# A change to a kernel

A Trainium2 kernel in Tile for eight cores. Each change is traced through the code before it is run; then its result is given, and at the end why.

## The inputs

From the reference program:

~~~python
kernel_name = 'mk_prb_d2_jaxref_r4_18b752'
~~~

The reference program's inputs, by name, type and shape, before any split over the cores:

~~~text
L0_attn_x: bfloat16 [8, 512, 256]
L0_attn_W_DKV: bfloat16 [256, 64]
L0_attn_W_UK: bfloat16 [64, 256]
L0_attn_W_UV: bfloat16 [64, 256]
L0_attn_W_UQ: bfloat16 [256, 256]
L0_attn_W_O: bfloat16 [256, 256]
L0_ffn_w1_w: bfloat16 [1024, 256]
L0_ffn_w1_s: bfloat16 [1024]
L0_ffn_w2_w: bfloat16 [1024, 256]
L0_ffn_w2_s: bfloat16 [1024]
L0_ffn_h1_w: bfloat16 [1024, 1024]
L0_ffn_h1_s: bfloat16 [1024]
L0_ffn_h2_w: bfloat16 [1024, 1024]
L0_ffn_h2_s: bfloat16 [1024]
L0_ffn_w3_w: bfloat16 [256, 1024]
L0_ffn_w3_s: bfloat16 [256]
L1_attn_Wqkv: bfloat16 [768, 256]
L1_attn_Wout: bfloat16 [256, 256]
L1_attn_Wpos: bfloat16 [16, 4]
L1_attn_coeffs: bfloat16 [4, 101]
L1_ffn_controller: bfloat16 [256, 16, 4]
L1_ffn_f1: bfloat16 [256, 16, 4, 64]
L1_ffn_f2: bfloat16 [16, 4, 64, 256]
L1_ffn_bias: bfloat16 [16, 4, 64]
~~~

## The kernel

This version passes the check below.

~~~python
import numpy as np
import ml_dtypes
import concourse.bass as bass
import concourse.tile as tile
from concourse import mybir
from concourse.replica_groups import get_cc_xor_peer_info
BF = mybir.dt.bfloat16
F32 = mybir.dt.float32
I32 = mybir.dt.int32
A = mybir.ActivationFunctionType
OP = mybir.AluOpType
AX = mybir.AxisListType
_SHIFT = 20.0
_SUM_MIN = 1e-25
_SUM_MAX = 1e30
_BIAS_MAX = 15.0
_BATCH = ("core_a", "core_b", "hbm")
def input_shard_spec():
    return {"L0_attn_x": (_BATCH, None, None)}
def _const_bf16():
    c = np.zeros((128, 128 + 128 + 1024 + 32), np.float32)
    p = np.arange(128)
    c[:, 0:128] = np.eye(128)
    c[:, 128:256] = (np.arange(128)[None, :] >= p[:, None])
    u = np.abs(np.arange(1024) - 511).astype(np.float32)
    idx = np.round((u / np.float32(511)) * np.float32(127))
    idx = np.clip(idx, 0, 127)
    c[:, 256:288] = (p[:, None] // 16 == np.arange(32)[None, :])
    c[:, 288:1312] = np.maximum(idx[None, :] - p[:, None], 0) * (p[:, None] < 101)
    return c.astype(ml_dtypes.bfloat16)
def _const_f32():
    p = np.arange(128)
    c = np.zeros((128, 18), np.float32)
    c[:, 0] = (p // 16) % 2 == 0
    c[:, 1] = (p // 16) % 2 == 1
    c[:, 2:18] = np.linspace(0.0, 1e-6, 16, dtype=np.float32)[None, :]
    return c
def kernel(tc: tile.TileContext, ins: dict, outs: list) -> None:
    nc = tc.nc
    out = outs[0]
    cb_d = nc.inline_tensor(_const_bf16(), name="cb_const")
    cf_d = nc.inline_tensor(_const_f32(), name="cf_const")
    b_scr = nc.dram_tensor("b_scr", [16, 1024], F32)
    e_scr = nc.dram_tensor("e_scr", [16, 1024], BF)
    i_scr = nc.dram_tensor("i_scr", [32, 64, 256], BF)
    with (
        tc.sbuf_pool(name="wts", bufs=1) as wp,
        tc.sbuf_pool(name="act", bufs=1) as ap,
        tc.sbuf_pool(name="rot", bufs=4) as rp,
        tc.psum_pool(name="psc", bufs=2) as psc,
        tc.psum_pool(name="pctx", bufs=1) as pctx,
        tc.psum_pool(name="pmm", bufs=3) as pmm,
    ):
        with tc.block(schedule_with_timeline_sim=True):
            def load2(name, d, cols, eng=nc.sync):
                t = wp.tile([128, 2, cols], BF, name=name)
                eng.dma_start(t[:], d.rearrange("(a p) c -> p a c", p=128))
                return t
            def loadT(name, d, rows_, cols):
                t = wp.tile([128, cols // 128, rows_], BF, name=name)
                nc.sync.dma_start_transpose(t[:], d)
                return t
            warm = rp.tile([128, 512], BF, name="warm", tag="P", bufs=6)
            nc.vector.memset(warm[:], 0.0)
            wps = pmm.tile([128, 512], F32, name="mm", tag="mm")
            for _ in range(19):
                nc.tensor.matmul(wps[:], warm[:, 0:128], warm[:], start=True, stop=True)
            x_sb = ap.tile([128, 4, 256], BF, name="x_sb")
            nc.sync.dma_start(x_sb[:], ins["L0_attn_x"][:, :, :].rearrange("o (t p) d -> p (o t) d", p=128))
            ca = wp.tile([128, 288], BF, name="ca")
            nc.scalar.dma_start(ca[:], cb_d[:, 0:288])
            ident, causal, blk = ca[:, 0:128], ca[:, 128:256], ca[:, 256:288]
            cf = wp.tile([128, 18], F32, name="cf")
            nc.scalar.dma_start(cf[:], cf_d[:, :])
            maskE, maskO = cf[:, 0:1], cf[:, 1:2]
            wdkv = load2("wdkv", ins["L0_attn_W_DKV"][:, :], 64, nc.scalar)
            wuq = load2("wuq", ins["L0_attn_W_UQ"][:, :], 256, nc.scalar)
            wuk = wp.tile([64, 256], BF, name="wuk")
            nc.scalar.dma_start(wuk[:], ins["L0_attn_W_UK"][:, :])
            wuv = wp.tile([64, 256], BF, name="wuv")
            nc.scalar.dma_start(wuv[:], ins["L0_attn_W_UV"][:, :])
            w1T = loadT("w1T", ins["L0_ffn_w1_w"][:, :], 1024, 256)
            w2T = loadT("w2T", ins["L0_ffn_w2_w"][:, :], 1024, 256)
            rows = wp.tile([64, 128], BF, name="rows")
            for i, k in enumerate(("L0_ffn_w1_s", "L0_ffn_w2_s", "L0_ffn_h1_s", "L0_ffn_h2_s")):
                nc.gpsimd.dma_start(rows[8 * i : 8 * i + 8, :], ins[k][:].rearrange("(m p) -> m p", p=128))
            nc.gpsimd.dma_start(
                rows[32:64, :], ins["L1_ffn_bias"][:, :, :].rearrange("e s f -> (e s f)").rearrange("(m p) -> m p", p=128)
            )
            coef = wp.tile([4, 101], BF, name="coef")
            nc.gpsimd.dma_start(coef[:], ins["L1_attn_coeffs"][:, :])
            wposT = wp.tile([4, 16], BF, name="wposT")
            nc.gpsimd.dma_start(wposT[:], ins["L1_attn_Wpos"][:, :].rearrange("h f -> f h"), allow_slow_non_contiguous=True)
            w3s = wp.tile([128, 256], BF, name="w3s")
            nc.gpsimd.dma_start(w3s[:], ins["L0_ffn_w3_s"][:].partition_broadcast(128))
            h1T = loadT("h1T", ins["L0_ffn_h1_w"][:, :], 1024, 1024)
            cm = wp.tile([128, 1024], BF, name="cm")
            nc.sync.dma_start(cm[:], cb_d[:, 288:1312])
            h2T = loadT("h2T", ins["L0_ffn_h2_w"][:, :], 1024, 1024)
            w3T = loadT("w3T", ins["L0_ffn_w3_w"][:, :], 256, 1024)
            wo = load2("wo", ins["L0_attn_W_O"][:, :], 256)
            wqkvT = loadT("wqkvT", ins["L1_attn_Wqkv"][:, :], 768, 256)
            woutT = loadT("woutT", ins["L1_attn_Wout"][:, :], 256, 256)
            ctrl = wp.tile([128, 2, 2, 64], BF, name="ctrl")
            for i in range(2):
                nc.sync.dma_start(
                    ctrl[:, :, i, :], ins["L1_ffn_controller"][:, :, :].rearrange("d e s -> d (e s)").rearrange("(a p) c -> p a c", p=128)
                )
            def mmt(shape, dt=F32):
                return pmm.tile(shape, dt, name="mm", tag="mm")
            nh = ap.tile([128, 4], F32, name="nh")
            nc.gpsimd.memset(nh[:], -0.5)
            def transpose4(src, dst, flipped=None):
                for c in range(2):
                    ps = mmt([128, 512], BF)
                    for t in range(4):
                        nc.tensor.transpose(ps[:, 128 * t : 128 * t + 128], src[:, t, 128 * c : 128 * c + 128], ident)
                    nc.vector.tensor_copy(dst[:, c, :], ps[:])
                    if flipped is not None:
                        nc.vector.tensor_copy(
                            flipped[:, c, :].rearrange("p (t k) -> p t k", t=4),
                            ps[:].rearrange("p (t k) -> p t k", t=4)[:, :, ::-1],
                        )
            rec = ap.tile([128, 128], F32, name="rec")
            cnt = ap.tile([128, 2], BF, name="cnt")
            def count_safe(layer):
                r = rec[:, 64 * layer : 64 * layer + 64]
                ok = rp.tile([128, 64], F32, name="ok", tag="ok", bufs=2)
                nc.vector.tensor_scalar(ok[:], r, 1.0 / _SUM_MAX, None, OP.is_ge)
                nc.vector.scalar_tensor_tensor(
                    ok[:], r, 1.0 / _SUM_MIN, ok[:], OP.is_le, OP.mult, accum_out=cnt[:, layer : layer + 1]
                )
            def unsafe_flag():
                ps = mmt([1, 1])
                nc.tensor.matmul(ps[:], cnt[:, 0:1], ones[:], start=True, stop=False)
                nc.tensor.matmul(ps[:], b_ok[:], ones[0:16, :], start=False, stop=False)
                nc.tensor.matmul(ps[:], cnt[:, 1:2], ones[:], start=False, stop=True)
                flag = ap.tile([1, 1], I32, name="flag")
                nc.vector.tensor_scalar(flag[:], ps[:], 2 * 8192 + 16 - 0.5, None, OP.is_lt)
                return flag
            def safe_attention(qT, keys, v_sb, ctx, causal_layer):
                band = wp.tile([128, 896], F32, name="band", tag="w1T")
                if causal_layer:
                    nc.gpsimd.memset(band[:, 0:384], 0.0)
                    nc.gpsimd.memset(band[:, 384:896], -1e30)
                    nc.vector.tensor_tensor(band[:, 384:512], causal, ident, OP.subtract)
                    nc.vector.tensor_scalar(band[:, 384:512], band[:, 384:512], -1e30, None, OP.mult)
                with tc.For_i(0, 4, 1) as qt:
                    qx = rp.tile([128, 2, 128], BF, name="qx", tag="t2", bufs=2)
                    nc.vector.tensor_copy(qx[:], qT[:, :, bass.ds(qt * 128, 128)])
                    for h in range(16):
                        c = h // 8
                        rows_, kx = keys(h)
                        if not causal_layer:
                            band = wp.tile([128, 896], F32, name="band", tag="w1T")
                            nc.sync.dma_start(band[:], bass.AP(b_scr, 1024 * h, [[1, 128], [1, 896]]))
                        sps = psc.tile([128, 2, 512], F32, name="sps", tag="sps")
                        nc.tensor.matmul(sps[:, 0, :], qx[rows_, c, :], kx, start=True, stop=True)
                        lgt = rp.tile([128, 512], F32, name="lgt", tag="th", bufs=2)
                        if causal_layer:
                            nc.vector.scalar_tensor_tensor(
                                lgt[:], sps[:, 0, :], 0.25, band[:, bass.ds(384 - qt * 128, 512)], OP.mult, OP.add
                            )
                        else:
                            for kt in range(4):
                                k_ = slice(128 * kt, 128 * kt + 128)
                                nc.vector.scalar_tensor_tensor(
                                    lgt[:, k_], sps[:, 0, k_], 0.25, band[:, bass.ds(384 - 128 * kt + qt * 128, 128)], OP.mult, OP.add
                                )
                        st = rp.tile([128, 4], F32, name="sst", tag="sst")
                        nc.vector.tensor_reduce(st[:, 0:1], lgt[:], AX.X, OP.max)
                        nc.vector.tensor_scalar(st[:, 1:2], st[:, 0:1], -1.0, None, OP.mult)
                        P = rp.tile([128, 512], BF, name="P", tag="P", bufs=6)
                        nc.scalar.activation(P[:], lgt[:], A.Exp, bias=st[:, 1:2], accum_out=st[:, 2:3])
                        nc.vector.reciprocal(st[:, 3:4], st[:, 2:3])
                        tps = mmt([128, 512], BF)
                        for kt in range(4):
                            nc.tensor.transpose(tps[:, 128 * kt : 128 * kt + 128], P[:, 128 * kt : 128 * kt + 128], ident)
                        PT = rp.tile([128, 512], BF, name="PT", tag="P", bufs=6)
                        nc.vector.tensor_copy(PT[:], tps[:])
                        ops = mmt([128, 16])
                        for kt in range(4):
                            nc.tensor.matmul(
                                ops[:], PT[:, 128 * kt : 128 * kt + 128], v_sb[:, kt, h, 0:16], start=kt == 0, stop=kt == 3
                            )
                        nc.vector.tensor_scalar(
                            ctx[:, bass.ds(qt, 1), 16 * h : 16 * h + 16].rearrange("p a d -> p (a d)"), ops[:], st[:, 3:4], None, OP.mult
                        )
            eps = wp.tile([128, 1], F32, name="eps")
            nc.gpsimd.memset(eps[:], 1e-5)
            shift = wp.tile([128, 1], F32, name="shift")
            nc.gpsimd.memset(shift[:], -_SHIFT)
            ones = wp.tile([128, 1], BF, name="ones")
            nc.gpsimd.memset(ones[:], 1.0)
            blkf = ap.tile([128, 8], F32, name="blkf")
            nc.vector.tensor_copy(blkf[:], blk[:, 0:8])
            sc = wp.tile([128, 64], F32, name="sc")
            ps = mmt([128, 64], BF)
            nc.tensor.transpose(ps[:], rows[:], ident[0:64, 0:64])
            nc.vector.tensor_copy(sc[:], ps[:])
            w1h = wp.tile([128, 8], F32, name="w1h")
            nc.vector.tensor_scalar(w1h[:], sc[:, 0:8], 0.5, None, OP.mult)
            s12 = wp.tile([128, 8], F32, name="s12")
            nc.vector.tensor_tensor(s12[:], w1h[:], sc[:, 8:16], OP.mult)
            h1s, h2s, ebias = sc[:, 16:24], sc[:, 24:32], sc[:, 32:64]
            xn0 = ap.tile([128, 4, 256], BF, name="xn0")
            xn0T = ap.tile([128, 2, 512], BF, name="xn0T")
            st0 = ap.tile([128, 4, 6], F32, name="st0")
            mv0 = ap.tile([128, 4, 2], F32, name="mv0")
            rs0 = ap.tile([128, 4], F32, name="rs0")
            for i in range(2):
                for t in (2 * i, 2 * i + 1):
                    nc.vector.bn_stats(st0[:, t, :], x_sb[:, t, :])
                    nc.vector.bn_aggr(mv0[:, t, :], st0[:, t, :])
                pair = rs0[:, 2 * i : 2 * i + 2]
                nc.scalar.activation(pair, mv0[:, 2 * i : 2 * i + 2, 1], A.Sqrt, bias=eps[:])
                nc.vector.reciprocal(pair, pair)
                for t, eng in ((2 * i, nc.vector), (2 * i + 1, nc.gpsimd)):
                    eng.tensor_scalar(xn0[:, t, :], x_sb[:, t, :], mv0[:, t, 0:1], rs0[:, t : t + 1], OP.subtract, OP.mult)
                tp = mmt([128, 2, 256], BF)
                for c in range(2):
                    for t in range(2):
                        nc.tensor.transpose(tp[:, c, 128 * t : 128 * t + 128], xn0[:, 2 * i + t, 128 * c : 128 * c + 128], ident)
                cp = nc.scalar.copy if i else nc.vector.tensor_copy
                cp(xn0T[:, :, 256 * i : 256 * i + 256], tp[:])
            qT = ap.tile([128, 2, 512], BF, name="qT", bufs=2)
            kE = ap.tile([128, 2, 512], BF, name="kE")
            kO = ap.tile([128, 2, 512], BF, name="kO")
            v_sb = ap.tile([128, 4, 16, 17], BF, name="v_sb", bufs=2)
            nc.gpsimd.memset(v_sb[:, :, :, 16:17], 1.0)
            ckvT = ap.tile([64, 512], BF, name="ckvT")
            ps = mmt([64, 512])
            for a in range(2):
                nc.tensor.matmul(ps[:], wdkv[:, a, :], xn0T[:, a, :], start=a == 0, stop=a == 1)
            nc.vector.tensor_copy(ckvT[:], ps[:])
            def qk0(c):
                ps = mmt([128, 512])
                for a in range(2):
                    nc.tensor.matmul(ps[:], wuq[:, a, 128 * c : 128 * c + 128], xn0T[:, a, :], start=a == 0, stop=a == 1)
                nc.scalar.copy(qT[:, c, :], ps[:])
                ps = mmt([128, 512])
                nc.tensor.matmul(ps[:], wuk[:, 128 * c : 128 * c + 128], ckvT[:], start=True, stop=True)
                nc.scalar.activation(kE[:, c, :], ps[:], A.Copy, scale=maskE)
                nc.vector.tensor_scalar(kO[:, c, :], ps[:], maskO, None, OP.mult)
            qk0(0)
            for t in range(2):
                ps = mmt([128, 2, 256])
                for i in range(2):
                    tt = 2 * t + i
                    nc.tensor.matmul(ps[:, i, :], ckvT[:, 128 * tt : 128 * tt + 128], wuv[:], start=True, stop=True)
                nc.vector.tensor_copy(v_sb[:, 2 * t : 2 * t + 2, :, 0:16], ps[:].rearrange("p t (h d) -> p t h d", h=16))
            ctx = ap.tile([128, 4, 256], BF, name="ctx", bufs=2)
            def score(dst, qT, kx, rows_, c, kt, q0, W):
                nc.tensor.matmul(
                    dst, kx[rows_, c, 128 * kt : 128 * kt + 128], qT[rows_, c, q0 : q0 + W], start=True, stop=True
                )
            def keys0(h):
                r = 32 * (h % 8 // 2)
                return slice(r, r + 32), (kO if h % 2 else kE)[r : r + 32, h // 8, :]
            def pv(cps, P, v_sb, kt, q0, heads, g, qts, first, last):
                for n, i in enumerate(heads):
                    for qt in qts:
                        nc.tensor.matmul(
                            cps[:, qt, i, :],
                            P(n)[:, 128 * qt - q0 : 128 * qt - q0 + 128],
                            v_sb[:, kt, 4 * g + i, :],
                            start=first and n == 0 and qt == qts[0],
                            stop=last and n == len(heads) - 1 and qt == qts[-1],
                            skip_group_check=True,
                        )
            def scores4(qT, kE, kO, g, kt, q0, W):
                sps = psc.tile([128, 2, 2, 256], F32, name="sps", tag="sps")
                for par, kx in enumerate((kE, kO)):
                    for j in range(2):
                        r = 64 * (g % 2) + 32 * j
                        score(sps[:, j, par, 0:W], qT, kx, slice(r, r + 32), g // 2, kt, q0, W)
                P = rp.tile([128, 2, 2, 256], BF, name="P", tag="P", bufs=6)
                e = nc.scalar.activation(P[:, :, :, 0:W], sps[:, :, :, 0:W], A.Exp, bias=shift[:], scale=0.25)
                return P, e
            def scores2(qT, kx, g, kt, q0, W):
                sps = psc.tile([128, 2, 512], F32, name="sps", tag="sps")
                for j in range(2):
                    r = 64 * (g % 2) + 32 * j
                    score(sps[:, j, 0:W], qT, kx, slice(r, r + 32), g // 2, kt, q0, W)
                P = rp.tile([128, 2, 512], BF, name="P", tag="P", bufs=6)
                e = nc.scalar.activation(P[:, :, 0:W], sps[:, :, 0:W], A.Exp, bias=shift[:], scale=0.25)
                return P, e
            def behind(ins, other):
                tc.add_manual_dep(
                    ins.ins,
                    other.ins.name,
                    mybir.DependencyInfo(mybir.DependencyClass.NoSync, mybir.DependencyReason.DATA),
                    reason="order on the engine",
                )
            def finish_group(cps, g, rec, ctx):
                rg = rec[:, 16 * g : 16 * g + 16].rearrange("p (t r) -> p t r", t=4)
                nc.vector.reciprocal(rg, cps[:, :, :, 16])
                nc.vector.tensor_tensor(
                    ctx[:, :, 64 * g : 64 * g + 64].rearrange("p t (r d) -> p t r d", r=4),
                    cps[:, :, :, 0:16],
                    rg.unsqueeze(3).to_broadcast([128, 4, 4, 16]),
                    OP.mult,
                )
            state = {}
            def l0_front(g, kt):
                W = 512 - 128 * kt
                q0 = 128 * kt
                out_ = []
                if W <= 256:
                    P, e = scores4(qT, kE, kO, g, kt, q0, W)
                    diag = P[:, :, :, 0:128].rearrange("p j k q -> p (j k) q")
                    nc.vector.tensor_tensor(diag, diag, causal.unsqueeze(1).to_broadcast([128, 4, 128]), OP.mult)
                    out_.append((lambda n: P[:, n // 2, n % 2, :], range(4)))
                else:
                    for par, kx in enumerate((kE, kO)):
                        P, e = scores2(qT, kx, g, kt, q0, W)
                        diag = P[:, :, 0:128]
                        nc.vector.tensor_tensor(diag, diag, causal.unsqueeze(1).to_broadcast([128, 2, 128]), OP.mult)
                        out_.append((lambda n, P=P: P[:, n, :], (par, 2 + par)))
                state["exp"] = e
                return out_
            def l0_back(g, kt, parts):
                if kt == 0:
                    state["cps"] = pctx.tile([128, 4, 4, 17], F32, name="cps", tag="cps")
                for n, (P, heads) in enumerate(parts):
                    pv(state["cps"], P, v_sb, kt, 128 * kt, heads, g, range(kt, 4), kt == 0 and n == 0, kt == 3)
                if kt == 3:
                    finish_group(state["cps"], g, rec[:, 0:64], ctx)
            hT = ap.tile([128, 8, 512], BF, name="hT")
            u1 = ap.tile([128, 8, 512], BF, name="u1")
            g1 = u1
            g2 = ap.tile([128, 8, 512], BF, name="g2", tag="hT")
            def ffn_in(m):
                if m % 2:
                    pair = psc.tile([128, 2, 512], F32, name="sps", tag="sps")
                    pa, pb = pair[:, 0, :], pair[:, 1, :]
                else:
                    pa, pb = mmt([128, 512])[:], mmt([128, 512])[:]
                for w, p_ in ((w1T, pa), (w2T, pb)):
                    for a in range(2):
                        nc.tensor.matmul(p_, w[:, a, 128 * m : 128 * m + 128], xn0T[:, a, :], start=a == 0, stop=a == 1)
                th = rp.tile([128, 512], F32, name="th", tag="th", bufs=2)
                nc.scalar.activation(th[:], pa, A.Tanh, scale=w1h[:, m : m + 1])
                t2 = rp.tile([128, 512], F32, name="t2", tag="t2", bufs=2)
                nc.vector.scalar_tensor_tensor(t2[:], th[:], 1.0, pa, OP.add, OP.mult)
                nc.vector.scalar_tensor_tensor(hT[:, m, :], pb, s12[:, m : m + 1], t2[:], OP.mult, OP.mult)
            def ffn_h1(m):
                ps = mmt([128, 512])
                for a in range(8):
                    nc.tensor.matmul(ps[:], h1T[:, a, 128 * m : 128 * m + 128], hT[:, a, :], start=a == 0, stop=a == 7)
                nc.vector.tensor_scalar(u1[:, m, :], ps[:], h1s[:, m : m + 1], None, OP.mult)
            b_ok = wp.tile([16, 1], BF, name="b_ok")
            E = wp.tile([128, 16, 896], BF, name="E")
            At = wp.tile([101, 16], BF, name="At")
            e_sb = ap.tile([16, 1024], BF, name="e_sb", tag="xn1F")
            def bias_rows(i):
                psb = mmt([16, 512])
                nc.tensor.matmul(psb[:], At[:], cm[0:101, 512 * i : 512 * i + 512], start=True, stop=True)
                return psb
            def position_bias():
                psA = mmt([101, 16])
                nc.tensor.matmul(psA[:], coef[:], wposT[:], start=True, stop=True)
                nc.vector.tensor_scalar(At[:], psA[:], 1.0 / 127.0, None, OP.mult)
                lim = wp.tile([16, 2], F32, name="lim")
                for i in range(2):
                    ps = bias_rows(i)
                    e_ = e_sb[:, 512 * i : 512 * i + 512]
                    nc.vector.tensor_reduce(lim[:, i : i + 1], ps[:], AX.X, OP.max, apply_absolute_value=True)
                    nc.scalar.activation(e_, ps[:], A.Exp)
                nc.vector.tensor_scalar(lim[:, 1:2], lim[:, 1:2], _BIAS_MAX, None, OP.is_le)
                nc.vector.scalar_tensor_tensor(b_ok[:], lim[:, 0:1], _BIAS_MAX, lim[:, 1:2], OP.is_le, OP.mult)
                nc.sync.dma_start(e_scr[:, :], e_sb[:])
                nc.sync.dma_start(E[:], bass.AP(e_scr, 0, [[1, 128], [1024, 16], [1, 896]]))
            def store_bias():
                b_sb = ap.tile([16, 1024], F32, name="b_sb", tag="x1")
                for i in range(2):
                    nc.vector.tensor_copy(b_sb[:, 512 * i : 512 * i + 512], bias_rows(i)[:])
                nc.sync.dma_start(b_scr[:, :], b_sb[:])
            def load_f1(tag):
                t = wp.tile([128, 2, 4096], BF, name="f1", tag=tag)
                nc.sync.dma_start(
                    t[:], ins["L1_ffn_f1"][:, :, :, :].rearrange("d e s f -> d (e s f)").rearrange("(a p) c -> p a c", p=128)
                )
                return t
            f2 = wp.tile([128, 32, 256], BF, name="f2")
            nc.sync.dma_start(
                f2[:], ins["L1_ffn_f2"][:, :, :, :].rearrange("e s f d -> (e s f) d").rearrange("(a p) d -> p a d", p=128)
            )
            w3x = w3T
            nc.gpsimd.tensor_tensor(w3x[:], w3T[:], w3s[:].unsqueeze(1).to_broadcast([128, 8, 256]), OP.mult)
            quads = [(g, kt) for g in range(4) for kt in range(4)]
            parts = {}
            for m in range(8):
                ffn_in(m)
                if m == 1:
                    parts[0] = l0_front(*quads[0])
                if m == 3:
                    qk0(1)
                if m == 5:
                    parts[1] = l0_front(*quads[1])
                    l0_back(*quads[0], parts[0])
            for i in range(2, 17):
                if i < 16:
                    parts[i] = l0_front(*quads[i])
                l0_back(*quads[i - 1], parts[i - 1])
                if i >= 4 and i % 2 == 0:
                    ffn_h1(i // 2 - 2)
                if i == 4:
                    position_bias()
            ffn_h1(7)
            for m in range(4):
                gelu = nc.scalar.activation(g1[:, 2 * m : 2 * m + 2, :], u1[:, 2 * m : 2 * m + 2, :], A.Gelu)
                behind(gelu, state["exp"])
            count_safe(0)
            def turn_ctx(ctx):
                ctxT = ap.tile([128, 2, 512], BF, name="ctxT")
                transpose4(ctx, ctxT)
                return ctxT
            def ffn_h2(hf, ms):
                cols = slice(256 * hf, 256 * hf + 256)
                for m in ms:
                    ps = mmt([128, 256])
                    for a in range(8):
                        nc.tensor.matmul(ps[:], h2T[:, a, 128 * m : 128 * m + 128], g1[:, a, cols], start=a == 0, stop=a == 7)
                    state["gelu"] = nc.scalar.activation(g2[:, m, cols], ps[:], A.Gelu, scale=h2s[:, m : m + 1])
            class Layer1:
                def __init__(self, ctxT):
                    self.ctxT = ctxT
                    self.x1 = ap.tile([128, 4, 256], F32, name="x1")
                    self.xn1 = ap.tile([128, 4, 256], BF, name="xn1")
                    self.xn1T = ap.tile([128, 2, 512], BF, name="xn1T", tag="xn0T")
                    self.xn1F = ap.tile([128, 2, 512], BF, name="xn1F", tag="xn1F")
                    self.st = ap.tile([128, 4, 6], F32, name="st1")
                    self.mv = ap.tile([128, 4, 2], F32, name="mv1")
                    self.rs = ap.tile([128, 4], F32, name="rs1")
                    self.qT = ap.tile([128, 2, 512], BF, name="qT", bufs=2)
                    self.kM = ap.tile([128, 8, 2, 512], BF, name="kM")
                    self.v = ap.tile([128, 4, 16, 17], BF, name="v_sb", bufs=2)
                    nc.gpsimd.memset(self.v[:, :, :, 16:17], 1.0)
                    self.ctx = ap.tile([128, 4, 256], BF, name="ctx", bufs=2)
                    self.lg = ap.tile([128, 32, 16], F32, name="lg")
                    self.mx = ap.tile([128, 32], F32, name="mx")
                    self.perm = ap.tile([128, 512], BF, name="perm")
                    self.permT = ap.tile([128, 4, 64], BF, name="permT")
                    self.R = wp.tile([128, 4, 8, 64], BF, name="R", tag="w1T")
                    self.S = wp.tile([128, 4, 4, 128], BF, name="S", tag="w2T")
                    nc.gpsimd.memset(self.S[:], 0.0)
                    self.selT = None
                def norm(self, hf):
                    x1, xn1, st, mv, rs = self.x1, self.xn1, self.st, self.mv, self.rs
                    for i in range(2):
                        t = 2 * hf + i
                        ts_ = slice(128 * t, 128 * t + 128)
                        ps = mmt([128, 256])
                        for c in range(2):
                            nc.tensor.matmul(ps[:], self.ctxT[:, c, ts_], wo[:, c, :], start=c == 0, stop=False)
                        for a in range(8):
                            nc.tensor.matmul(ps[:], g2[:, a, ts_], w3x[:, a, :], start=False, stop=a == 7)
                        nc.vector.tensor_tensor(x1[:, t, :], ps[:], x_sb[:, t, :], OP.add)
                        nc.vector.bn_stats(st[:, t, :], x1[:, t, :])
                        nc.vector.bn_aggr(mv[:, t, :], st[:, t, :])
                        nc.vector.tensor_scalar(rs[:, t : t + 1], mv[:, t, 1:2], 1e-5, None, OP.add)
                        nc.gpsimd.tensor_tensor(rs[:, t : t + 1], rs[:, t : t + 1], nh[:, 0:1], OP.pow)
                        nc.vector.tensor_scalar(
                            xn1[:, t, :], x1[:, t, :], mv[:, t, 0:1], rs[:, t : t + 1], OP.subtract, OP.mult
                        )
                def turn(self, hf):
                    for i in range(2):
                        t = 2 * hf + i
                        ts_ = slice(128 * t, 128 * t + 128)
                        tp = mmt([128, 2, 128], BF)
                        for c in range(2):
                            nc.tensor.transpose(tp[:, c, :], self.xn1[:, t, 128 * c : 128 * c + 128], ident)
                        nc.scalar.copy(self.xn1T[:, :, ts_], tp[:])
                        nc.vector.tensor_copy(self.xn1F[:, :, ts_], tp[:, :, ::-1])
                def keys(self, h):
                    return slice(0, 128), self.kM[:, h % 8, h // 8, :]
                def qkv(self, hf):
                    cols = slice(256 * hf, 256 * hf + 256)
                    for c in range(2):
                        ps = mmt([128, 2, 256])
                        for which in (1, 0):
                            o = 256 * which + 128 * c
                            for a in range(2):
                                nc.tensor.matmul(
                                    ps[:, which, :],
                                    wqkvT[:, a, o : o + 128],
                                    self.xn1T[:, a, cols],
                                    start=a == 0,
                                    stop=a == 1,
                                )
                        kT = rp.tile([128, 256], BF, name="kT", tag="kT", bufs=2)
                        nc.vector.tensor_copy(
                            kT[:].rearrange("p (t k) -> p t k", t=2), ps[:, 1, :].rearrange("p (t k) -> p t k", t=2)[:, :, ::-1]
                        )
                        for m in range(8):
                            if m < 4:
                                nc.vector.tensor_scalar(self.kM[:, m, c, cols], kT[:], blkf[:, m : m + 1], None, OP.mult)
                            else:
                                nc.gpsimd.tensor_scalar(self.kM[:, m, c, cols], kT[:], blkf[:, m : m + 1], 0.0, OP.mult, OP.add)
                        nc.scalar.copy(self.qT[:, c, cols], ps[:, 0, :])
                    ps = mmt([128, 2, 256])
                    for i in range(2):
                        t = 2 * hf + i
                        for a in range(2):
                            nc.tensor.matmul(
                                ps[:, i, :], self.xn1F[:, a, 128 * t : 128 * t + 128], wqkvT[:, a, 512:768], start=a == 0, stop=a == 1
                            )
                    nc.vector.tensor_copy(
                        self.v[:, 2 * hf : 2 * hf + 2, :, 0:16], ps[:].rearrange("p t (h d) -> p t h d", h=16)
                    )
                def choose(self, hf):
                    gs = slice(16 * hf, 16 * hf + 16)
                    lg, mx, perm, permT, R, S = self.lg, self.mx, self.perm, self.permT, self.R, self.S
                    ps = mmt([128, 256])
                    for a in range(2):
                        nc.tensor.matmul(
                            ps[:], ctrl[:, a, :, :].rearrange("p i e -> p (i e)"), self.xn1T[:, a, 256 * hf : 256 * hf + 256], start=a == 0, stop=a == 1
                        )
                    nc.vector.tensor_tensor(
                        lg[:, gs, :],
                        ps[:].rearrange("e (g t) -> e g t", t=16),
                        cf[:, 2:18].unsqueeze(1).to_broadcast([128, 16, 16]),
                        OP.add,
                    )
                    nc.vector.tensor_reduce(mx[:, gs], lg[:, gs, :], AX.X, OP.max)
                    nc.vector.tensor_tensor(
                        perm[:, 256 * hf : 256 * hf + 256].rearrange("e (g t) -> e g t", t=16),
                        lg[:, gs, :],
                        mx[:, gs].unsqueeze(2).to_broadcast([128, 16, 16]),
                        OP.is_equal,
                    )
                    t2_ = slice(2 * hf, 2 * hf + 2)
                    psP = mmt([128, 2, 64], BF)
                    for i in range(2):
                        t = 2 * hf + i
                        nc.tensor.transpose(psP[:, i, :], perm[0:64, 128 * t : 128 * t + 128], ident[0:64, 0:64])
                    nc.vector.tensor_copy(permT[:, t2_, :], psP[:])
                    for gp in range(2):
                        half = slice(64 * gp, 64 * gp + 64)
                        blocks = S[half, t2_, :, :]
                        nc.vector.tensor_copy(
                            bass.AP(blocks.tensor, blocks.offset + 16 * gp, [blocks.ap[0], blocks.ap[1], [160, 4], [1, 16]]),
                            perm[half, 256 * hf : 256 * hf + 256].rearrange("p (t q i) -> p t q i", t=2, q=4)[
                                :, :, :, 16 * gp : 16 * gp + 16
                            ],
                        )
                    for g in range(8):
                        eng = nc.vector if hf else nc.gpsimd
                        eng.tensor_scalar(R[:, t2_, g, :], permT[:, t2_, :], blkf[:, g : g + 1], 0.0, OP.mult, OP.add)
                def gather(self, t, c):
                    if self.selT is None:
                        self.selT = ap.tile([128, 2, 64, 32], BF, name="selT", tag="u1")
                    ps = mmt([128, 8, 64])
                    nc.tensor.matmul(ps[:], self.xn1[:, t, 128 * c : 128 * c + 128], self.R[:, t, :, :], start=True, stop=True)
                    cp = nc.scalar.copy if c else nc.vector.tensor_copy
                    cp(self.selT[:, c, :, 8 * t : 8 * t + 8], ps[:].rearrange("p g e -> p e g"))
                def experts_in(self, b, q):
                    if b == 0 and q == 0:
                        self.innerT = ap.tile([128, 32, 32], BF, name="innerT")
                    if q == 0:
                        self.pin = mmt([128, 16, 32])
                    ps = self.pin
                    for pr in range(4 * q, 4 * q + 4):
                        for half in range(2):
                            es = 2 * (16 * b + pr) + half
                            for a in range(2):
                                nc.tensor.matmul(
                                    ps[64 * half : 64 * half + 64, pr, :],
                                    self.f1[:, a, 64 * es : 64 * es + 64],
                                    self.selT[:, a, es, :],
                                    start=a == 0,
                                    stop=a == 1,
                                )
                    if q == 3:
                        tmp = rp.tile([128, 16, 32], BF, name="itmp", tag="itmp", bufs=2)
                        nc.vector.tensor_tensor(
                            tmp[:], ps[:], ebias[:, 16 * b : 16 * b + 16].unsqueeze(2).to_broadcast([128, 16, 32]), OP.add
                        )
                        nc.vector.tensor_scalar(self.innerT[:, 16 * b : 16 * b + 16, :], tmp[:], 0.0, None, OP.max)
                def experts_out(self, cp):
                    if cp == 0:
                        self.inter = ap.tile([128, 8, 2, 256], BF, name="inter", tag="u1")
                    inter = self.inter
                    if cp >= 0:
                        pst = [mmt([128, 2, 256]) for _ in range(2)]
                        for c2 in range(2):
                            for j in range(4):
                                for half in range(2):
                                    pr = 4 * (2 * cp + c2) + j
                                    nc.tensor.matmul(
                                        pst[half][32 * j : 32 * j + 32, c2, :],
                                        self.innerT[64 * half : 64 * half + 64, pr, :],
                                        f2[64 * half : 64 * half + 64, pr, :],
                                        start=True,
                                        stop=True,
                                        skip_group_check=True,
                                    )
                        for half in range(2):
                            nc.vector.tensor_copy(inter[:, 2 * cp : 2 * cp + 2, half, :], pst[half][:])
                    if cp == 0:
                        self.inter2 = wp.tile([128, 16, 256], BF, name="inter2")
                    iv = i_scr[:, :, :].rearrange("g (c j h) d -> j g c h d", c=8, j=4)
                    c2_ = slice(2 * cp, 2 * cp + 2)
                    for j in range(4):
                        nc.sync.dma_start(iv[j, :, c2_], inter[32 * j : 32 * j + 32, c2_, :, :])
                    for gp in range(2):
                        p0 = 64 * gp + 16 * cp
                        nc.sync.dma_start(
                            self.inter2[p0 : p0 + 16, :, :],
                            i_scr[:, :, :].rearrange("(n a) e d -> a e n d", a=2)[gp, 16 * cp : 16 * cp + 16],
                        )
                def moe_steps(self):
                    for hf in range(2):
                        for t in (2 * hf, 2 * hf + 1):
                            for c in range(2):
                                yield lambda t=t, c=c: self.gather(t, c)
                    for b in range(2):
                        for q in range(4):
                            yield lambda b=b, q=q: self.experts_in(b, q)
                    for cp in range(4):
                        yield lambda cp=cp: self.experts_out(cp)
                    yield from self.scatter_steps()
                def scatter_steps(self):
                    for hf in range(2):
                        for t in (2 * hf, 2 * hf + 1):
                            yield lambda t=t: self.scatter(t)
                        yield lambda hf=hf: self.out_project(0, hf)
                def scatter(self, t):
                    if t == 0:
                        self.ctxT = ap.tile([128, 2, 512], BF, name="ctxT")
                        self.fin = [mmt([128, 2, 256]) for _ in range(2)]
                    for q in range(4):
                        nc.tensor.matmul(
                            self.fin[t // 2][:, t % 2, :],
                            self.S[:, t, q, :],
                            self.inter2[:, 4 * t + q, :],
                            start=t % 2 == 0 and q == 0,
                            stop=False,
                            skip_group_check=True,
                        )
                def out_project(self, c, hf):
                    ps = psc.tile([128, 256], BF, name="sps", tag="sps") if c else mmt([128, 256], BF)
                    for i in range(2):
                        nc.tensor.transpose(
                            ps[:, 128 * i : 128 * i + 128], self.ctx[:, 2 * hf + i, 128 * c : 128 * c + 128], ident
                        )
                    cp = nc.scalar.copy if hf and c else nc.vector.tensor_copy
                    cp(self.ctxT[:, c, 256 * hf : 256 * hf + 256], ps[:])
                    for t in (2 * hf, 2 * hf + 1):
                        nc.tensor.matmul(
                            self.fin[hf][:, t % 2, :],
                            self.ctxT[:, c, 128 * t : 128 * t + 128],
                            woutT[:, c, :],
                            start=False,
                            stop=c == 1 and t % 2 == 1,
                            skip_group_check=True,
                        )
                def result(self, hf):
                    nc.vector.tensor_tensor(
                        res[:, 2 * hf : 2 * hf + 2, :], self.fin[hf][:], self.x1[:, 2 * hf : 2 * hf + 2, :], OP.add
                    )
                def scored(self, dst, g, first, n, kt, q0, W, after=None, eng=nc.vector):
                    sps = psc.tile([128, n, W], F32, name="sps", tag="sps")
                    off = 384 - 128 * kt + q0
                    h0 = 4 * g + first
                    for i in range(n):
                        rows_, kx = self.keys(h0 + i)
                        nc.tensor.matmul(
                            sps[:, i, :], kx[:, 128 * kt : 128 * kt + 128], self.qT[rows_, g // 2, q0 : q0 + W], start=True, stop=True
                        )
                    e = nc.scalar.activation(dst, sps[:], A.Exp, bias=shift[:], scale=0.25)
                    if after is not None:
                        behind(e, after)
                    eng.tensor_tensor(dst, dst, E[:, h0 : h0 + n, off : off + W], OP.mult)
                def early(self, g, kt, after):
                    self.scored(paa[:, g, kt, :, :], g, 0, 4, kt, 0, 256, after)
                def front(self, g, kt, part):
                    if kt < 2:
                        P = rp.tile([128, 4, 256], BF, name="P", tag="P", bufs=6)
                        self.scored(P[:], g, 0, 4, kt, 256, 256)
                    else:
                        P = rp.tile([128, 2, 512], BF, name="P", tag="P", bufs=6)
                        eng = nc.gpsimd if part == 0 and g < 3 else nc.vector
                        self.scored(P[:], g, 2 * part, 2, kt, 0, 512, None, eng)
                    return lambda n: P[:, n, :]
                def back(self, g, kt, part, P):
                    if kt == 0:
                        self.cps = pctx.tile([128, 4, 4, 17], F32, name="cps", tag="cps")
                        for k in range(2):
                            pv(self.cps, lambda n: paa[:, g, k, n, :], self.v, k, 0, range(4), g, range(2), k == 0, False)
                    if kt < 2:
                        pv(self.cps, P, self.v, kt, 256, range(4), g, range(2, 4), False, False)
                    else:
                        pv(self.cps, P, self.v, kt, 0, (2 * part, 2 * part + 1), g, range(4), False, kt == 3 and part == 1)
                    if kt == 3 and part == 1:
                        finish_group(self.cps, g, rec[:, 64:128], self.ctx)
            res = ap.tile([128, 4, 256], BF, name="res", tag="xn0")
            paa = wp.tile([128, 4, 2, 4, 256], BF, name="paa", tag="h1T")
            l1 = Layer1(turn_ctx(ctx))
            ffn_h2(0, range(8))
            l1.norm(0)
            ffn_h2(1, range(4))
            l1.turn(0)
            ffn_h2(1, range(4, 6))
            l1.qkv(0)
            ffn_h2(1, range(6, 8))
            l1.f1 = load_f1("h2T")
            last_gelu = state["gelu"]
            l1.early(0, 0, last_gelu)
            l1.early(0, 1, last_gelu)
            l1.norm(1)
            l1.choose(0)
            l1.turn(1)
            l1.early(1, 0, last_gelu)
            l1.early(1, 1, last_gelu)
            l1.qkv(1)
            l1.choose(1)
            l1.early(2, 0, last_gelu)
            l1.early(2, 1, last_gelu)
            steps = l1.moe_steps()
            for kt in range(2):
                l1.early(3, kt, last_gelu)
                for _ in range(2):
                    next(steps)()
            units = [(g, kt, part) for g in range(4) for kt in range(4) for part in range(1 + kt // 2)]
            many = [0, 1, 1, 1, 1, 0, 1, 1, 2, 1, 2, 1] + [1, 1, 1, 1] + [0] * 3 + [1, 1, 1, 1, 2]
            for i, u in enumerate(units):
                parts[u] = l1.front(*u)
                if i:
                    l1.back(*units[i - 1], parts[units[i - 1]])
                for _ in range(many[i]):
                    step = next(steps, None)
                    if step:
                        step()
            l1.back(*units[-1], parts[units[-1]])
            count_safe(1)
            flag = unsafe_flag()
            for hf in range(2):
                l1.out_project(1, hf)
                l1.result(hf)
            every = wp.tile([128, 4, 8, 256], BF, name="every", tag="h2T")
            for t in range(4):
                for r in range(2):
                    nc.gpsimd.memset(every[:, t, 4 * r : 4 * r + 4, :], 0.0)
        unsafe = nc.values_load(flag[0:1, 0:1], min_val=0, max_val=1)
        with tc.If(unsafe > 0, preferred_fallthrough_block=False):
            ctx_s = ap.tile([128, 4, 256], BF, name="ctx", bufs=2)
            safe_attention(qT, keys0, v_sb, ctx_s, True)
            store_bias()
            again = Layer1(turn_ctx(ctx_s))
            again.f1 = load_f1("h1T")
            for hf in range(2):
                again.norm(hf)
                again.turn(hf)
                again.qkv(hf)
                again.choose(hf)
            steps = list(again.moe_steps())
            for step in steps[:-6]:
                step()
            safe_attention(again.qT, again.keys, again.v, again.ctx, False)
            for step in steps[-6:]:
                step()
            for hf in range(2):
                again.out_project(1, hf)
                again.result(hf)
        lands = [every[:, t, :, :] for t in range(4)]
        with tc.collective(replica_groups=[list(range(8))], shared_outs=[every[:]], sems=4) as cc:
            for arm in tc.SwitchCoreId([mybir.EngineType.Pool]):
                rank = arm.logical % 8
                base = arm.logical - rank
                if rank:
                    to = get_cc_xor_peer_info(arm.logical, rank, node_id_4=arm.node_id_4)
                    for t in range(4):
                        cc.remote_dma(
                            lands[t][:, rank, :],
                            res[:, t, :],
                            remote_sem=cc.sems[t],
                            pid=to.peer_pid,
                            routing_id=to.peer_routing_id,
                            dma_engine_mask=to.peer_dma_mask,
                        )
                else:
                    cc.wait_entry_barrier(synchronizes=[every[:]])
                    total = sum(
                        get_cc_xor_peer_info(base + r, r, node_id_4=arm.node_id_4).peer_dma_mask.bit_count() for r in range(1, 8)
                    )
                    for t in range(4):
                        cc.wait_inc(cc.sems[t], total, acquire=[lands[t]])
        for t in range(4):
            o = out[:, 128 * t : 128 * t + 128, :].rearrange("r p d -> p r d")
            nc.scalar.dma_start(o[:, 0:1, :], res[:, t : t + 1, :])
            nc.sync.dma_start(o[:, 1:8, :], lands[t][:, 1:8, :])
~~~

## The check

Each version is built for the chip and then run in the instruction-level simulator with its race detector on. The run must end, and the outputs must be finite and agree with the reference within bounds. A version can fail by a data race, a semaphore race, a deadlock, NaN or inf, wrong values, a read of memory that it has not written, or a refusal by the build. The simulator fills memory that was never written with NaN and refuses most reads of bytes that still belong to an earlier tile. Tile gives a tile its slot at its first write; tiles of one tag take their slots in the order in which the code first writes them, while other ready work may be reordered; a deadlock over slots is found when the kernel is built.

## Change 1, to the kernel above

~~~diff
--- before.py
+++ after.py
@@ -618,8 +618,8 @@
                     for b in range(2):
                         for q in range(4):
                             yield lambda b=b, q=q: self.experts_in(b, q)
-                    for cp in range(4):
-                        yield lambda cp=cp: self.experts_out(cp)
+                        for cp in (2 * b, 2 * b + 1):
+                            yield lambda cp=cp: self.experts_out(cp)
                     yield from self.scatter_steps()
                 def scatter_steps(self):
                     for hf in range(2):
@@ -724,7 +724,7 @@
                 for _ in range(2):
                     next(steps)()
             units = [(g, kt, part) for g in range(4) for kt in range(4) for part in range(1 + kt // 2)]
-            many = [0, 1, 1, 1, 1, 0, 1, 1, 2, 1, 2, 1] + [1, 1, 1, 1] + [0] * 3 + [1, 1, 1, 1, 2]
+            many = [0, 1, 1, 1, 1, 0, 2, 2, 1, 1, 2, 2, 1, 1] + [0] * 4 + [1] * 6
             for i, u in enumerate(units):
                 parts[u] = l1.front(*u)
                 if i:
~~~

### Trace

1. Hunk 1, in `moe_steps`, moves the `experts_out` yields inside the `b` loop. The order becomes in(0,0..3), out(0), out(1), in(1,0..3), out(2), out(3). It touches `selT` and `inter` (both tag "u1"), `pin` and `pst` (tag "mm"), `innerT`, `inter2` and `i_scr`. Hunk 2 rewrites `many`, which sets how many steps run per unit.

2. Does the new `many` still drain the steps? `units` has 4·(1+1+2+2) = 24 entries. The new list has 14+4+6 = 24 entries, so `many[i]` never goes out of range. Steps are 8 gather + 8 in + 4 out + 6 scatter = 26, of which four run beside `l1.early(3, kt, ...)`. The list sums to 0+1+1+1+1+0+2+2+1+1+2+2+1+1 = 16, plus 6, giving 22. All 26 run.

3. Placement by hand: units 1–4 take the last four gathers. Unit 6 takes in(0,0) and in(0,1); unit 7 takes in(0,2) and in(0,3). Unit 8 takes out(0), unit 9 out(1). Units 10 and 11 take in(1,0..3). Units 12 and 13 take out(2) and out(3). Units 18–23 take the six scatter steps.

4. Data needed by out(0) and out(1): `pr = 4 * (2 * cp + c2) + j` covers 0–7 for cp=0 and 8–15 for cp=1. in(0,3) writes `self.innerT[:, 16 * b : 16 * b + 16, :]`, that is 0–15. So every element is written first, and cp=2,3 use 16–31, written by in(1,3). On values the interleaving is consistent.

5. The fallback arm slices `steps[:-6]`. The last six are still the `scatter_steps` yields, so that split is unaffected.

6. Now the slots of "u1". `ap` has bufs=1 and neither tile overrides it. `selT` is 2·64·32·2 = 8192 bytes per partition, and `inter` 8·2·256·2 = 8192, as is `u1`. There is one slot, taken in turn by `u1`, `selT` and `inter`. Question: when can `inter` be first written? Its first write is `nc.vector.tensor_copy(inter[:, 2 * cp : 2 * cp + 2, half, :], pst[half][:])` at cp=0. It needs the release of `selT`, which depends on all accessors of `selT`.

7. The last accessors of `selT` are `self.selT[:, a, es, :]` in `experts_in`, with es = 2·(16·b+pr)+half. For b=1 that is es 32–63, in steps coded after out(1). Formerly all eight in-steps stood before out(0), so the release needed nothing later. Now the copy of out(0) has to wait for matmuls of in(1,0..3). That alone is a forward wait; it could resolve if those matmuls can be issued ahead.

8. Can they be? in(1,0) does `self.pin = mmt([128, 16, 32])`, tag "mm", pool `pmm` with bufs=3. First writes of the tag around there, in code order, are pin(b=0), pst0[0], pst0[1], pst1[0], pst1[1], pin(b=1). `front` uses `psc` and `back` uses `pctx`, so no other "mm" tile stands between.

9. Slots by hand: pin(b=0) is read last by the `tmp` add of in(0,3) and is freed. The two pst0 tiles take two slots, and pst1[0] takes the third. pst1[1] needs a slot, but pst0[0] and pst0[1] are freed only by their copies into `inter`, which wait on `selT`. pst1[0] is freed only by its own copy into the same `inter`, which waits likewise. pin(b=1) comes after pst1[1] in the tag's order.

10. The cycle closes: pst1[1] waits for a pst copy; that copy waits for the "u1" slot; the slot waits for in(1,*) matmuls on `selT`; these write pin(b=1), which waits behind pst1[1]. Reordering other ready work does not help, since every link is a slot wait or tag order.

11. Could `inter` escape by landing on bytes still read, which would be a fault of another kind? The slot is given at the first write and only once freed, so no overlapping read arises; the wait stays. The remaining places, `i_scr` and `inter2`, keep their cp ranges: `p0 = 64 * gp + 16 * cp` with 16 rows each, unchanged.

12. Weighing: step counts, values and the fallback split are sound. The "u1" and "mm" cycle is independent of schedule and is met while the build assigns slots, before anything runs. The forecast is a deadlock found at build time.

Verdict before the run: it deadlocks (chance of passing: 3 in 100).

### Result

The version deadlocked.

~~~text
concourse.bass_interp.DeadlockException: Deadlock detected!
Tile every_2005 (needed by I-2006, InstMemset from kernel.py::745) is waiting for a slot of tag 'h2T' of pool 'wts' (bufs=1); all of that tag's slots are held by f1_1075.
Tile mm_1554 (needed by I-1556, InstMatmult from kernel.py::591) is waiting for a slot of tag 'mm' (without tag= or offset=, a tile's tag is its name) of pool 'pmm' (bufs=3); all of that tag's slots are held by mm_1512, mm_1513, mm_1553.
Tile inter_1511 (needed by I-1530, InstTensorCopy from kernel.py::600) is waiting for a slot of tag 'u1' of pool 'act' (bufs=1); all of that tag's slots are held by selT_1248.
If the tiles on a line above must be live at the same time, raise bufs= for their tag or give some of them another tag.
Core 0, ins I-1533, InstDMACopy from kernel.py::606 deadlocked waiting for instruction I-1530, InstTensorCopy from kernel.py::600 to complete in instruction I-1533
Core 0, ins I-1533, InstDMACopy from kernel.py::606 deadlocked waiting for instruction I-1531, InstTensorCopy from kernel.py::600 to complete in instruction I-1533
Core 0, ins I-1537, InstDMACopy from kernel.py::609 deadlocked waiting for instruction I-1535, InstDMACopy from kernel.py::606 to complete in instruction I-1537
Core 0, ins I-1537, InstDMACopy from kernel.py::609 deadlocked waiting for in
~~~

## Trying a fix

Steps 6 to 10 hold. inter_1511 waits on selT_1248; mm_1554 is pst1[1], refused while mm_1512, mm_1513 and mm_1553, the earlier pst tiles, stay; every_2005 behind f1_1075 is a follower. inter must leave "u1"; a full-size tag overfills SBUF, so 2048-byte tiles use "th".

~~~diff
--- before.py
+++ after.py
@@ -580,7 +580,5 @@
                         nc.vector.tensor_scalar(self.innerT[:, 16 * b : 16 * b + 16, :], tmp[:], 0.0, None, OP.max)
                 def experts_out(self, cp):
-                    if cp == 0:
-                        self.inter = ap.tile([128, 8, 2, 256], BF, name="inter", tag="u1")
-                    inter = self.inter
+                    inter = rp.tile([128, 2, 2, 256], BF, name="inter", tag="th", bufs=2)
                     if cp >= 0:
                         pst = [mmt([128, 2, 256]) for _ in range(2)]
@@ -598,5 +596,5 @@
                                     )
                         for half in range(2):
-                            nc.vector.tensor_copy(inter[:, 2 * cp : 2 * cp + 2, half, :], pst[half][:])
+                            nc.vector.tensor_copy(inter[:, :, half, :], pst[half][:])
                     if cp == 0:
                         self.inter2 = wp.tile([128, 16, 256], BF, name="inter2")
@@ -604,5 +602,5 @@
                     c2_ = slice(2 * cp, 2 * cp + 2)
                     for j in range(4):
-                        nc.sync.dma_start(iv[j, :, c2_], inter[32 * j : 32 * j + 32, c2_, :, :])
+                        nc.sync.dma_start(iv[j, :, c2_], inter[32 * j : 32 * j + 32, :, :, :])
                     for gp in range(2):
                         p0 = 64 * gp + 16 * cp
~~~

The pst copies now need a "th" slot, last used by ffn_in, so both out(0) and out(1) free their PSUM tiles without waiting for selT. The third inter waits only for DMAs that store the first. The size equals th's 2048 bytes, so the SBUF total stays. The remaining risk is the fallback, where lgt shares the tag inside a loop; those inter tiles are all stored before it, so it weighs little. Chance of passing: 89 in 100.

The patched version passed the check.

The pass confirms that moving `inter` onto the `th` slots breaks the cycle, with the interleaving kept; the patched version was not run on a chip. This cures the fault. It gives up the one tile that held all four steps: the copies of out(2) wait for the stores of out(0). "inter must leave "u1"" is too strong: the tiles of cp 2 and 3 are first written after the last reader of `selT` in code order and could stay there, and giving `selT` another slot instead would also remove the wait. The SBUF limit was not tested, nor does the result show whether the `If` arm ran.

## Why change 1 failed

The rule, as the check above states it: a slot is given at a tile's first write, in code order within a tag. So a write that needs a freed slot may not be what lets the earlier tile's last reader be issued. The message agrees with the first half; the order within the tag is not printed there. Before the change, every in-step stood before out(0), so the release of `selT` needed nothing coded later.

On a chip. The build stops while the instructions are being ordered, so no program exists and nothing reaches a chip.

The trace in hindsight. The trace's forecast was right. Steps 6 to 10 hold and decided it. The message shows the waits of `inter` and of the fourth `pst` tile as slot lines and names the holders; the wait of the b=1 `pin` follows from the code.

Recounted: 26 steps, four of them taken beside the `l1.early(3, ...)` calls and 22 by `many`; 24 units; 8192 bytes each for `u1`, `selT` and the failing version's `inter`; es 32 to 63 for b=1. In the patched version each `inter` takes 2·2·256·2 = 2048 bytes, the size of a `th` tile.

The result settles step 11's doubt: `inter` waited for its slot and did not land on `selT`. The trace named no second fault, and the run of the patched version showed none. No step rested on left-out lines.

To carry over. When steps are moved so that a tile which needs an earlier tile's slot is first written before that tile's last reader in code order, check whether that reader needs, itself or behind other tiles in its tag's order, a slot that is freed only after the later tile's first write.
